# A change to a kernel

A Trainium2 kernel in raw Bass. Each change is traced through the code before it is run; then its result is given, and at the end why.

## The inputs

From the reference program:

~~~python
kernel_name = 'mk_gnn_resnorm_d4_gnn_r8_32de70'
~~~

The reference program's inputs, by name, type and shape:

~~~text
x: float32 [6250, 128]
src: int32 [206250]
dst: int32 [206250]
edge_type_32: int32 [206250]
edge_weight: float32 [206250]
edge_weight1: float32 [206250, 1]
L0_gnn_W_msg_1: float32 [128, 128]
L0_gnn_b_msg_1: float32 [128]
L0_gnn_W_msg_2: float32 [128, 128]
L0_gnn_b_msg_2: float32 [128]
L0_gnn_W_msg_3: float32 [128, 128]
L0_gnn_b_msg_3: float32 [128]
L0_gnn_W_att_1: float32 [256, 1]
L0_gnn_b_att_1: float32 [1]
L0_gnn_W_att_2: float32 [256, 1]
L0_gnn_b_att_2: float32 [1]
L0_gnn_W_att_3: float32 [256, 1]
L0_gnn_b_att_3: float32 [1]
L0_gnn_W_c1: float32 [256, 128]
L0_gnn_b_c1: float32 [128]
L0_gnn_W_c2: float32 [128, 128]
L0_gnn_b_c2: float32 [128]
L1_gnn_W_proj: float32 [128, 128]
L1_gnn_w_edge: float32 [256]
L1_gnn_ln_gamma: float32 [128]
L1_gnn_ln_beta: float32 [128]
L2_gnn_weight: float32 [8, 128, 128]
L2_gnn_w_comp: float32 [32, 8]
L2_gnn_loop_weight: float32 [128, 128]
L2_gnn_h_bias: float32 [128]
L3_gnn_W: float32 [128, 128]
L3_gnn_b: float32 [128]
L3_gnn_gamma: float32 [128]
L3_gnn_beta: float32 [128]
~~~

## The kernel

This version passes the check below. Parts that the changes do not touch are left out, as marked.

~~~python
from contextlib import ExitStack
import numpy as np
import concourse.bass as bass
from concourse import mybir
F32 = mybir.dt.float32
BF16 = mybir.dt.bfloat16
I32 = mybir.dt.int32
U16 = mybir.dt.uint16
U8 = mybir.dt.uint8
U32 = mybir.dt.uint32
ALU = mybir.AluOpType
ACT = mybir.ActivationFunctionType
AX = mybir.AxisListType
P = 128
# ... lines 15 to 17 left out
WIN = 32
# ... lines 19 to 21 left out
GRP = 4
# ... lines 23 to 27 left out
HALF = WIN // 2
# ... lines 29 to 44 left out
RELS, BASES = 32, 8
# ... lines 46 to 54 left out
def bcast_mid(ap, n):
    return ap.unsqueeze(1).to_broadcast([ap.shape[0], n, ap.shape[1]])
# ... lines 57 to 76 left out
def on(ins, sem, value):
    if not isinstance(value, int) or value > 0:
        ins.wait_op(sem, value, "sem-ge")
    return ins
# ... lines 81 to 98 left out
def scope(nc, ctx):
    def sb(name, shape, dt=F32):
        return ctx.enter_context(nc.sbuf_tensor(name, shape, dt))
    def ps(name, shape, dt=F32):
        return ctx.enter_context(nc.psum_tensor(name, shape, dt))
    def sem(name):
        return ctx.enter_context(nc.semaphore(name))
    return sb, ps, sem
# ... lines 107 to 109 left out
        def _(pool):
            pool.sem_clear(range(sh.first_sem, SEM_END))
def build_constants(nc, sh):
    with ExitStack() as ctx:
        sb, ps, sem = scope(nc, ctx)
        zeroed, ident_ok, iota_ok = sem("zeroed"), sem("ident_ok"), sem("iota_ok")
        placed = sem("placed")
        block = ctx.enter_context(nc.Block())
        @block.gpsimd
        def _(pool):
            build_identity(nc, pool, sh.ident, zeroed, ident_ok)
            pool.iota(sh.iota[:], pattern=[[1, WIN]], base=0, channel_multiplier=0,
                      allow_small_or_imprecise_dtypes=True)
            pool.memset(sh.ones[:], 1.0)
            pool.memset(sh.eps[:], LN_EPS)
            pool.memset(sh.zero[:], 0.0)
            pool.iota(sh.lane[:], pattern=[[1, 1]], base=0, channel_multiplier=1,
                      allow_small_or_imprecise_dtypes=True)
        @block.vector
        def _(v):
            v.memset(sh.place[:], 0.0).then_inc(placed, 1)
            v.wait_ge(placed, 1)
            v.wait_ge(ident_ok, 1)
            v.tensor_copy(sh.ident_bf[:], sh.ident[:])
            for k in range(4):
                for q in range(4):
                    rows = slice(WIN * k, WIN * k + WIN)
                    v.tensor_copy(sh.place[rows, q, WIN * q:WIN * q + WIN], sh.ident[rows, rows])
# ... lines 138 to 141 left out
def build_tiles_and_tables(nc, sh, w, packed, win_dram, slot_dram, need_dram, block_dram):
# ... lines 143 to 146 left out
    with ExitStack() as ctx:
        sb, ps, sem = scope(nc, ctx)
# ... lines 149 to 241 left out
        block = ctx.enter_context(nc.Block())
# ... lines 243 to 298 left out
        def _(pool):
# ... lines 300 to 325 left out
            for k in range(BCHUNKS):
                pool.indirect_dma_start(
                    out=edge_rows[:, k, :], out_offset=None,
                    in_=w["dst"].rearrange("(a b) -> a b", b=ROW),
                    in_offset=bass.IndirectOffsetOnAxis(ap=row_i[:, k:k + 1], axis=0),
# ... lines 331 to 334 left out
            for k in range(CHUNKS):
                pool.indirect_dma_start(
                    out=raw[:, k].rearrange("p a b -> p (a b)"), out_offset=None,
                    in_=packed.rearrange("t k e -> t (k e)"),
                    in_offset=bass.IndirectOffsetOnAxis(ap=tile_off[:, k:k + 1], axis=0),
# ... lines 340 to 476 left out
        def _(v):
# ... lines 478 to 486 left out
            def finish_batch(i):
# ... lines 488 to 490 left out
                v.tensor_tensor(biased, psC[:, 0:BN].rearrange("p (j f) -> p j f", f=D),
                                bcast_mid(b3_row, BT), ALU.add).then_inc(biased_ok, 1)
                at_least(v, stored[b], 16 * (i // 2))
                terms = psC[:, BN:BN + 6 * BT].rearrange("p (j s k) -> p j s k", s=2, k=3)
                then(v.tensor_tensor(src_part, terms[:, :, 0, :], bcast_mid(b_att, BT), ALU.add))
# ... lines 496 to 500 left out
            def convert(k):
# ... lines 502 to 505 left out
                then(v.tensor_scalar(clipped, rel, 0.0, float(HALF - 1), op0=ALU.max, op1=ALU.min))
                then(v.tensor_tensor(rel, rel, clipped, ALU.is_equal))
                then(v.scalar_tensor_tensor(out=inside, in0=rel, scalar=FAR, in1=clipped,
                                            op0=ALU.mult, op1=ALU.add))
                then(v.tensor_tensor(near, inside, bcast_last(lift[:, chunks], P), ALU.add))
                then(v.tensor_scalar(inside, inside, -FAR, None, op0=ALU.add))
# ... lines 512 to 535 left out
            for k in range(BCHUNKS):
                then(v.tensor_scalar(less, edge_rows[:, k, :], thr_col[:, k:k + 1], 0.0,
                                     op0=ALU.is_lt, op1=ALU.add, accum_out=partial[:, k:k + 1]))
            v.wait_ge(const, 2)
            then(v.scalar_tensor_tensor(out=bound[:, 0:BCHUNKS], in0=row_f, scalar=float(ROW),
                                        in1=partial, op0=ALU.mult, op1=ALU.add))
# ... lines 542 to 546 left out
            then(v.tensor_scalar(edge_i[:, 1, :], ps_next, float(P - 1), None, op0=ALU.add))
# ... lines 548 to 552 left out
            then(v.tensor_tensor(npair, npair, some, ALU.mult))
            v.sem_inc(npair_ok, 1)
            then(v.tensor_scalar(cut, cut, 0.0, None, op0=ALU.is_gt))
            v.tensor_tensor(per_block[:, :, 0], cut, some, ALU.mult)
# ... lines 557 to 568 left out
            then(v.scalar_tensor_tensor(out=tile_f, in0=spare, scalar=float(TCOLS), in1=tile_f,
                                        op0=ALU.mult, op1=ALU.add))
            then(v.tensor_scalar(tile_f, tile_f, float(TILES), None, op0=ALU.min))
            v.tensor_copy(tile_off, tile_f).then_inc(off_ok, 1)
            then(v.scalar_tensor_tensor(out=block_f, in0=spare, scalar=-float(BCHUNKS * P), in1=block_of,
                                        op0=ALU.mult, op1=ALU.add))
            then(v.tensor_copy(block_i, block_f))
            v.tensor_scalar(base, block_f, float(HALF), None, op0=ALU.mult)
            then(v.tensor_scalar(odd_i, block_i, 1, None, op0=ALU.bitwise_and))
            then(v.tensor_copy(odd, odd_i))
            v.tensor_scalar(lift, odd, float(HALF), -FAR, op0=ALU.mult, op1=ALU.add)
            then(v.tensor_tensor(win_f, block_f, odd, ALU.subtract))
            then(v.tensor_scalar(win_f, win_f, 0.5, None, op0=ALU.mult))
# ... lines 582 to 591 left out
            then(v.tensor_scalar(last_i, last_i, float(PERIOD - 1), None, op0=ALU.is_equal))
            then(v.scalar_tensor_tensor(out=last_i, in0=turn_i, scalar=1.0, in1=last_i,
                                        op0=ALU.add, op1=ALU.mult))
            then(v.tensor_scalar(slot_i, tile_t, RING - 1, None, op0=ALU.bitwise_and))
            then(v.tensor_tensor(slot_i, slot_i, last_i, ALU.add))
# ... lines 597 to 599 left out
            then(v.tensor_scalar(last_i, last_i, float(APART_AT), None, op0=ALU.is_equal))
            then(v.scalar_tensor_tensor(out=last_i, in0=turn_i, scalar=float(RING + 2 - APART_AT % RING),
                                        in1=last_i, op0=ALU.add, op1=ALU.mult))
            then(v.tensor_tensor(slot_i, slot_i, last_i, ALU.add))
# ... lines 604 to 606 left out
            v.tensor_scalar(need_t[:], need_i, 1.0, float(GATHERS), op0=ALU.add,
# ... lines 608 to 615 left out
            v.tensor_scalar(free_i, ps_t[0:1, 0:GATHERS], 3.0, None, op0=ALU.add).then_inc(free_ok, 1)
# ... lines 617 to 712 left out
def windows_of(eng, nc, sh, name, row=None):
    return Table(eng, nc, f"{name}_window", sh.win_all if row is None else row, WINDOWS - 1)
def slots_of(eng, nc, sh, name, row=None, ahead=False):
# ... lines 716 to 735 left out
def gather_rows(pool, sh, layer, table, rows, slot_free):
    for g in range(GATHERS):
        if g >= RING_GROUPS:
            pool.wait_ge(slot_free, g - RING_GROUPS + 1)
        for t in range(GRP * g, GRP * g + GRP):
            if gathered_on_pool(layer, t):
                pool.indirect_dma_start(
                    out=rows[:, slot_of(t), :], out_offset=None, in_=table[:, :],
                    in_offset=bass.IndirectOffsetOnAxis(ap=sh.src_all[:, t:t + 1], axis=0),
# ... lines 745 to 806 left out
def pace_gathers(sp, sh, layer, used, slot_free, rows_ready, helper, w, scalar_rows=None):
# ... lines 808 to 825 left out
def add_up(v, sh, windows, out, summed, added, i, m, rows=P, width=AROW):
    n = group(i, m)
    into = windows.of(m)
    done, before = plus(v, n, 1), plus(v, n, 0)
    for u, window in enumerate(into):
# ... lines 831 to 833 left out
        ins = v.tensor_tensor(to, to, out[0:rows, m % 2, u, 0:width], ALU.add)
        if u == 0:
            on(ins, summed, done)
        else:
            on(ins, added[u - 1], done)
        ins.then_inc(added[u], 1)
class RelRows:
# ... lines 841 to 843 left out
    def load(self, act, sh, hotT_ok, n, m):
        at_least(act, hotT_ok, n - 3)
        pairs = sh.rel_rows[bass.ds(n * GRP, GRP), :].rearrange("(a t) e -> a (t e)", a=1)
        act.dma_start(self.rows[:, m % 4, :], pairs.to_broadcast([WIN, GRP * P])).then_inc(self.landed[m % 4], 16)
# ... lines 848 to 850 left out
class Turned:
    def __init__(self, sb, name, v, sh, rel, z_mm, hotT_ok):
        self.buf = sb(f"{name}_hotT", [WIN, 2, GRP * P], BF16)
        self.sh, self.rel, self.z_mm, self.hotT_ok = sh, rel, z_mm, hotT_ok
    def make(self, v, i, m):
# ... lines 856 to 858 left out
        on(v.tensor_scalar(self.buf[:, m % 2, :], self.rel.rows[:, m % 4, :], self.sh.lane[0:WIN, 0:1], None,
                           op0=ALU.is_equal), self.z_mm, two_ago).then_inc(self.hotT_ok, 1)
def attention_edges(nc, sh, w):
    with ExitStack() as ctx:
        sb, ps, sem = scope(nc, ctx)
        rows = sb("rows0", [P, SLOTS, TROW])
        helper = RowByRow(sb, sem, "l0", sh.table, rows)
# ... lines 866 to 874 stand in the diff
        hotT_ok, z_mm, z_ready = sem("hotT_ok"), sem("z_mm"), sem("z_ready")
        relu_ok, a_ready, hot_ok = sem("relu_ok"), sem("a_ready"), sem("hot_ok")
# ... lines 877 to 881 left out
        block = ctx.enter_context(nc.Block())
        ACT_ZERO = WINDOWS // 3 * AROW
        @block.sync
        def _(sp):
            wide.load(sp, sh)
            pace_gathers(sp, sh, 0, summed, slot_free, rows_ready, helper, w)
        @block.gpsimd
        def _(pool):
            gather_rows(pool, sh, 0, sh.table, rows, slot_free)
        @block.scalar
        def _(act):
            def weights(n, m):
# ... lines 894 to 896 left out
                act.activation(zr[:, b], z[:, b], ACT.Relu).then_inc(relu_ok, 1)
                act.wait_ge(relu_ok, n + 1)
                at_least(act, s_ready, n - 1)
                act.activation(a[:, b], zr[:, b], ACT.Exp).then_inc(a_ready, 1)
            slots = slots_of(act, nc, sh, "l0act", wide.slot)
            needs = Needs(act, nc, "l0act_need", sh.need_all)
            def take_terms(i, m):
# ... lines 904 to 908 left out
                at_least(act, z_mm, n - 1)
                act.wait_ge(rows_ready, need)
# ... lines 911 to 916 stand in the diff
            take_terms(None, 0)
            take_terms(None, 1)
            act.copy(sh.acc[:, 0:ACT_ZERO],
                     sh.zero[:, 0:1].to_broadcast([P, ACT_ZERO])).then_inc(zeroed, 1)
            weights(0, 0)
            @each_group(act)
            def _(i, m):
                n = group(i, m)
                weights(n + 1, m + 1)
                take_terms(i, m + 2)
                rel.load(act, sh, hotT_ok, n + 4, m + 4)
# ... lines 928 to 949 left out
            def _(i, m):
                terms(i, m + 1)
                n, b = group(i, m), m % 2
                found = slots.of(m, overtaken=True)
                pe.wait_ge(s_ready, n + 1)
                at_least(pe, added[GRP - 1], n - 1)
                for u, slot in enumerate(found):
                    mm = pe.matmul(out[:, b, u, 0:AROW], S[:, b, u].rearrange("p k d -> p (k d)"),
                                   flat[:, bass.ds(slot * TROW, AROW)], start=True, stop=True)
                mm.then_inc(summed, 1)
        @block.vector
        def _(v):
            windows = windows_of(v, nc, sh, "l0", wide.win)
            v.wait_ge(wide.landed, 32)
            def hot(i, m):
# ... lines 965 to 971 stand in the diff
                now = plus(v, n, 1)
                at_least(v, relu_ok, plus(v, n, -1))
                on(v.tensor_reduce(z[:, b], zps[:, b, 0:9 * GRP].rearrange("p (u s k) -> p u k s", s=3, k=3),
                                   axis=AX.X, op=ALU.add), z_mm, now).then_inc(z_ready, 1)
            def weigh(i, m):
# ... lines 977 to 979 left out
                on(v.tensor_tensor(S[:, b, :, 0:3, :],
                                   S[:, b, :, 3:4, :].to_broadcast([P, GRP, 3, WIN]),
                                   a[:, b].unsqueeze(3).to_broadcast([P, GRP, 3, WIN]),
# ... lines 983 to 988 stand in the diff
            scores(None, 0)
            weigh(None, 0)
            @each_group(v)
            def _(i, m):
                hot(i, m + 1)
                scores(i, m + 1)
                turned.make(v, i, m + 2)
                if not (i is None and m == 0):
                    add_up(v, sh, windows, out, summed, added, i, m - 1)
                if m % 4 == 0:
                    windows.load(i, m)
                weigh(i, m + 1)
            add_up(v, sh, windows, out, summed, added, None, GROUPS - 1)
class Chain:
    def __init__(self, eng, sem, turn=0, per_turn=0, base=0):
        self.eng, self.sem, self.start, self.per_turn = eng, sem, turn * per_turn + base, per_turn
# ... lines 1005 to 1012 left out
class Norm:
# ... lines 1014 to 1030 left out
    def apply(self, v, chain, y, turn):
        v.wait_ge(self.std_ok, turn + 1)
        chain.then(v.reciprocal(self.rstd[:], self.std[:]))
        for j in range(BT):
            ins = v.tensor_scalar(y[:, j, :], y[:, j, :], self.mean_var[:, j, 0:1],
                                  self.rstd[:, j:j + 1], op0=ALU.subtract, op1=ALU.mult)
# ... lines 1037 to 1050 left out
def set_zero(pool, sh, cols):
    return pool.tensor_copy(cols, sh.zero[0:cols.shape[0], 0:1].to_broadcast(list(cols.shape)))
def finish_attention(nc, sh, w):
    with ExitStack() as ctx:
        sb, ps, sem = scope(nc, ctx)
# ... lines 1056 to 1067 left out
        psA, psB, psC, psD = (ps(f"ps1{c}", [P, 1024]) for c in "ABCD")
# ... lines 1069 to 1077 left out
        block = ctx.enter_context(nc.Block())
# ... lines 1079 to 1091 left out
            def _(i, more):
                if more:
                    sp.wait_ge(x_T, i + 1)
                    sp.dma_start(x_rows, batch_rows(sh.xpad, i + 1)).then_inc(x_in, 16)
                sp.wait_ge(x1_ok, i + 1)
                sp.dma_start(batch_rows(sh.x1, i), y).then_inc(x1_out, 16)
            sp.wait_ge(x1_out, 16 * BATCHES)
        @block.gpsimd
        def _(pool):
            pool.wait_ge(inv_ok, 1)
            @each_batch(pool)
            def _(i):
                pool.wait_ge(norm_ok, i + 1)
                set_zero(pool, sh, sh.acc[0:2 * WIN, bass.ds(i * BW * AROW, BW * AROW)]).then_inc(cleared, 1)
                pool.wait_ge(cleared, i + 1)
# ... lines 1107 to 1164 left out
        def _(act):
            act.wait_ge(params, PARAMS)
            def first_part(i):
                act.wait_ge(hn, i + 1)
                act.copy(hnT[:], psB[:, 0:BN]).then_inc(hn_sb, 1)
# ... lines 1170 to 1173 left out
            def _(i, more):
                norm.scalar(act, sh, i)
                if more:
                    first_part(i + 1)
                act.wait_ge(h_mm, i + 1)
                at_least(act, stored, 16 * i)
                act.copy(table[:, :, 0:D], tiles_of(psB[:, 0:BN])).then_inc(feat_ok, 1)
                act.wait_ge(feat_ok, i + 1)
                act.wait_ge(terms_ok, i + 1)
                act.dma_start(batch_rows(sh.table1, i), table[:]).then_inc(stored, 16)
            act.wait_ge(stored, 16 * BATCHES)
        @block.vector
        def _(v):
# ... lines 1187 to 1195 left out
            once.then(v.scalar_tensor_tensor(out=inv[0:3 * WIN, :], in0=inv[0:3 * WIN, :],
                                             scalar=1.0 / 3.0, in1=inv_deg[0:3 * WIN, :],
                                             op0=ALU.mult, op1=ALU.mult))
# ... lines 1199 to 1202 left out
            def normalise_sums(i):
                at_least(v, hn, i)
                v.tensor_tensor(normed[:], window_slice(sh.acc, i * BW, AROW, BW)[0:3 * WIN, :, 0:D],
                                bcast_last(inv[0:3 * WIN, bass.ds(i * BW, BW)], D),
                                ALU.mult).then_inc(norm_ok, 1)
# ... lines 1208 to 1215 left out
            def _(i, more):
# ... lines 1217 to 1220 left out
                chain.then(v.tensor_tensor(y, tiles_of(psD[:, 0:BN]), bcast_mid(b_c2[:], BT), ALU.add))
# ... lines 1222 to 1248 left out
def softmax_edges(nc, sh, w):
    with ExitStack() as ctx:
        sb, ps, sem = scope(nc, ctx)
        rows = sb("rows1", [P, SLOTS, TROW])
# ... lines 1253 to 1259 stand in the diff
        leaky = sb("leaky1", [P, 2, GRP])
        a = sb("a1", [P, 2, GRP])
        w_all = sb("w_all1", [P, TCOLS])
# ... lines 1263 to 1268 stand in the diff
        w_in, top_ok, top_all, shift_link = sem("w_in"), sem("top_ok"), sem("top_all"), sem("shift_link")
        hotT_ok, z_mm, z_ok = sem("hotT_ok"), sem("z_mm"), sem("z_ok")
# ... lines 1271 to 1276 left out
        block = ctx.enter_context(nc.Block())
        @block.sync
        def _(sp):
            sp.dma_start(w_all[:], sh.w_dram).then_inc(w_in, 16)
            wide.load(sp, sh)
            pace_gathers(sp, sh, 1, summed, slot_free, rows_ready, helper, w)
            sp.wait_ge(w_in, 16)
        @block.gpsimd
        def _(pool):
            pool.wait_ge(top_ok, 1)
            pool.partition_all_reduce(top_both[:], top[:], P, bass.bass_isa.ReduceOp.max
                                      ).then_inc(top_all, 1)
            gather_rows(pool, sh, 1, sh.table1, rows, slot_free)
        @block.scalar
        def _(act):
# ... lines 1292 to 1299 left out
            def take_terms(i, m):
# ... lines 1301 to 1305 left out
                at_least(act, z_mm, n - 1)
                act.wait_ge(rows_ready, need)
# ... lines 1308 to 1313 stand in the diff
            take_terms(None, 0)
            take_terms(None, 1)
            weights(0, 0)
            @each_group(act)
            def _(i, m):
                n = group(i, m)
                weights(n + 1, m + 1)
                take_terms(i, m + 2)
                rel.load(act, sh, hotT_ok, n + 4, m + 4)
# ... lines 1323 to 1344 left out
            def _(i, m):
                terms(i, m + 1)
                n, b = group(i, m), m % 2
                found = slots.of(m, overtaken=True)
                pe.wait_ge(s_ready, n + 1)
                pe.wait_ge(ws_ok, n + 1)
                at_least(pe, added[GRP - 1], n - 1)
                for u, slot in enumerate(found):
                    mm = pe.matmul(out[0:2 * WIN, b, u, 0:AROW], S[:, b, u].rearrange("p k d -> p (k d)"),
                                   flat[:, bass.ds(slot * TROW, AROW)], start=True, stop=True)
                mm.then_inc(summed, 1)
        @block.vector
        def _(v):
            windows = windows_of(v, nc, sh, "l1", wide.win)
            v.wait_ge(wide.landed, 32)
            def scores(i, m):
# ... lines 1361 to 1364 left out
                v.tensor_reduce(pairs, zps[:, b, 0:3 * GRP].rearrange("p (u s) -> p u s", s=3),
                                axis=AX.X, op=ALU.add).then_inc(z_ok, 1)
            def leak(i, m):
# ... lines 1368 to 1371 left out
                on(v.scalar_tensor_tensor(out=leaky[:, b], in0=pairs, scalar=SLOPE, in1=pairs,
                                          op0=ALU.mult, op1=ALU.max), z_ok, now).then_inc(z_ready, 1)
            def hot(i, m):
                n, b = group(i, m), m % 2
# ... lines 1376 to 1382 stand in the diff
                                   ALU.mult), hot_ok, now).then_inc(ws_ok, 1)
            def weigh(i, m):
                n, b = group(i, m), m % 2
                now = plus(v, n, 1)
                on(v.tensor_tensor(S[:, b, :, 0, :], one_hots[:, b], bcast_last(a[:, b], WIN), ALU.mult),
                   a_ready, now).then_inc(s_ready, 1)
            v.tensor_reduce(top[:], sh.terms1[:].rearrange("p c k -> p k c"), axis=AX.X,
# ... lines 1390 to 1392 left out
            once.then(v.tensor_tensor(top[:, 0:1], top_both[:, 0:1], top_both[:, 1:2], ALU.add))
            once.then(v.scalar_tensor_tensor(out=top[:, 1:2], in0=top[:, 0:1], scalar=SLOPE,
                                             in1=top[:, 0:1], op0=ALU.mult, op1=ALU.max))
            once.then(v.tensor_scalar(sh.minus_shift[:], top[:, 1:2], -1.0, SHIFT_MARGIN,
                                      op0=ALU.mult, op1=ALU.add))
# ... lines 1398 to 1403 stand in the diff
            weigh(None, 0)
            @each_group(v)
            def _(i, m):
                scores(i, m + 1)
                hot(i, m + 1)
                leak(i, m + 1)
                turned.make(v, i, m + 2)
                if not (i is None and m == 0):
                    add_up(v, sh, windows, out, summed, added, i, m - 1, 2 * WIN)
                if m % 4 == 0:
                    windows.load(i, m)
                weigh(i, m + 1)
            add_up(v, sh, windows, out, summed, added, None, GROUPS - 1, 2 * WIN)
            last = Chain(v, far_link)
            last.then(v.tensor_scalar(far[:], sh.rel_all[:, 0:PAIRS], 0.0, NO_EDGE,
                                      op0=ALU.is_lt, op1=ALU.mult))
            last.then(v.tensor_tensor(far[:], far[:], z_all[:, 0:PAIRS], ALU.add))
            v.tensor_reduce(sh.best[:], far[:], axis=AX.X, op=ALU.max)
# ... lines 1422 to 1430 left out
def finish_softmax(nc, sh, w):
    with ExitStack() as ctx:
        sb, ps, sem = scope(nc, ctx)
# ... lines 1434 to 1441 left out
        deg = ps("deg2", [P, NODE_TILES])
# ... lines 1443 to 1451 left out
        block = ctx.enter_context(nc.Block())
# ... lines 1453 to 1471 left out
        def _(pool):
            pool.partition_all_reduce(best_all[:], sh.best[:], P, bass.bass_isa.ReduceOp.max
                                      ).then_inc(best_ok, 1)
        @block.tensor
        def _(pe):
            for q in range(4):
                col = sh.acc[WIN:2 * WIN, :].rearrange("p (c q f) -> p c q f", q=4, f=AROW)[:, :, q, D]
                mm = pe.matmul(deg[:], sh.place[WIN:2 * WIN, q, :], col, start=q == 0, stop=q == 3)
            mm.then_inc(deg_mm, 1)
        @block.scalar
        def _(act):
# ... lines 1483 to 1494 left out
            def clear(k):
                cols = slice(k * BW * AROW, (k + 1) * BW * AROW)
                act.copy(sh.acc[:, cols], sh.zero[:, 0:1].to_broadcast([P, BW * AROW])).then_inc(cleared, 1)
# ... lines 1498 to 1516 left out
        def _(v):
            once = Chain(v, small_link)
            v.wait_ge(best_ok, 1)
            v.scalar_tensor_tensor(out=score[:], in0=best_all[:], scalar=SLOPE, in1=best_all[:],
                                   op0=ALU.mult, op1=ALU.max).then_inc(score_ok, 1)
            v.wait_ge(small_ok, 1)
            once.then(v.tensor_scalar(small[:], small[:], 1e-6, None, op0=ALU.mult))
# ... lines 1524 to 1534 left out
            def divide_and_add(i):
                rows = rows_of(i)
                v.wait_ge(piece_in[piece_of[i]], GATHERED)
                chain.then(v.tensor_scalar(den[:, rows], sums[:, rows, D], small[:, 0:1], None, op0=ALU.add))
                chain.then(v.reciprocal(inv[:, rows], den[:, rows]))
                for c in range(BT * i, BT * i + BT):
                    ins = v.scalar_tensor_tensor(out=sums[:, c, 0:D], in0=sums[:, c, 0:D],
                                                 scalar=inv[:, c:c + 1], in1=x_all[:, c, :],
                                                 op0=ALU.mult, op1=ALU.add)
# ... lines 1544 to 1548 left out
            def prepare(i):
                rows = rows_of(i)
                invert_root(0, i)
                v.scalar_tensor_tensor(out=away[:, rows], in0=moments[0][:, rows, 0], scalar=-1.0,
                                       in1=std[0][:, rows], op0=ALU.mult, op1=ALU.mult).then_inc(root_ok, 1)
            def scale_and_shift(i):
                y = sums[:, rows_of(i), 0:D]
                v.wait_ge(normed, i + 1)
                chain.then(v.tensor_tensor(y, y, bcast_mid(gamma[:], BT), ALU.mult))
                v.tensor_tensor(y, y, bcast_mid(beta[:], BT), ALU.add).then_inc(shifted, 1)
            def add_input(i):
                rows = rows_of(i)
                v.wait_ge(gelu_ok, i + 1)
                chain.then(v.tensor_tensor(x_all[:, rows, :], sums[:, rows, 0:D], x_all[:, rows, :], ALU.add))
                moments_of(1, i, x_all[:, rows, :])
            def normalise(i):
                invert_root(1, i)
                for c in range(BT * i, BT * i + BT):
                    ins = v.tensor_scalar(x_all[:, c, :], x_all[:, c, :], moments[1][:, c, 0:1],
                                          std[1][:, c:c + 1], op0=ALU.subtract, op1=ALU.mult)
# ... lines 1569 to 1583 left out
def relation_edges(nc, sh, w):
    with ExitStack() as ctx:
        sb, ps, sem = scope(nc, ctx)
        rows, still = sb("rows2", [P, SLOTS, D]), sb("still2", [P, 2, GRP, D])
        helper = RowByRow(sb, sem, "l2", sh.x2, rows)
        one_hot = sb("one_hot2", [P, GRP, HALF])
        S = sb("S2", [P, 2, GRP, BASES, HALF])
        types, type_hot = sb("types2", [GRP * RELS, 4, P]), sb("type_hot", [GRP * RELS, 2, P], BF16)
# ... lines 1592 to 1604 stand in the diff
        type_ok, coef_mm, coef_ok, s_ready = sem("type_ok"), sem("coef_mm"), sem("coef_ok"), sem("s_ready")
        based, T_ok, summed, hot_ok = (sem(n) for n in ("based", "T_ok", "summed", "hot_ok"))
        plain_ok, split_ok, parts_ok = sem("plain_ok"), sem("split_ok"), sem("parts_ok")
        added = [sem(f"added{u}") for u in range(GRP)]
        block = ctx.enter_context(nc.Block())
        PARAMS = (2 + GRP) * 16
        assert GRP * RELS == P
        def load_types(act, n, j):
            at_least(act, type_ok, n - 3)
            pair_types = sh.type_rows[bass.ds(n * GRP, GRP), :]
            act.dma_start(types[:, j % 4, :],
                          pair_types.unsqueeze(1).to_broadcast([GRP, RELS, P])).then_inc(types_in[j % 4], 16)
        @block.sync
        def _(sp):
            sp.dma_start(w_base[:], w["L2_gnn_weight"].rearrange("b d f -> d b f")).then_inc(params, 16)
            sp.wait_ge(comp_zero, 1)
            for u in range(GRP):
                sp.dma_start(comp[RELS * u:RELS * u + RELS, BASES * u:BASES * u + BASES],
                             w["L2_gnn_w_comp"]).then_inc(params, 16)
            sp.dma_start(n_all[:], sh.n_dram).then_inc(params, 16)
            pace_gathers(sp, sh, 2, taken, slot_free, rows_ready, helper, w)
            sp.wait_ge(params, PARAMS)
        @block.gpsimd
        def _(pool):
            for u in range(GRP):
                at_least(pool, rel_ok, u)
                pool.iota(rel_id[RELS * u:RELS * u + RELS, :], pattern=[[1, 1]], base=0,
                          channel_multiplier=1, allow_small_or_imprecise_dtypes=True).then_inc(rel_ok, 1)
            gather_rows(pool, sh, 2, sh.x2, rows, slot_free)
        @block.scalar
        def _(act):
            slots, needs = slots_of(act, nc, sh, "l2"), Needs(act, nc, "l2_need", sh.need_all)
            flat = rows[:].rearrange("p r c -> p (r c)")
            def take_rows(i, m):
# ... lines 1639 to 1643 left out
                act.wait_ge(rows_ready, need)
                at_least(act, based, n - 1)
# ... lines 1646 to 1651 stand in the diff
            take_rows(None, 1)
            @each_group(act, EVEN_FIRST)
            def _(i, m):
                n = group(i, m)
                act.wait_ge(based, n + 1)
                if m % 2 == 0 and not (i is None and m < 4):
                    act.wait_ge(summed, halves(i, m) - 1)
                for u in range(GRP):
                    ins = act.copy(T[:, m // 2 % 2, :, m % 2, u, :],
                                   per_base[:, m % 2, u, :].rearrange("p (b d) -> p b d", d=HALF))
                ins.then_inc(T_ok, 1)
                load_types(act, n + 4, m)
                take_rows(i, m + 2)
# ... lines 1665 to 1667 left out
        def _(pe):
            def coefficients(n, b):
                pe.wait_ge(type_ok, n + 1)
                at_least(pe, coef_ok, n)
                pe.matmul(coef_ps[:], type_hot[:, b, :], comp_parts[:].rearrange("p s k -> p (s k)"), start=True,
                          stop=True).then_inc(coef_mm, 1)
            def over_bases(n, b):
                pe.wait_ge(T_ok, n + 1)
                at_least(pe, added[GRP - 1], n - 3)
                for k in range(BASES):
                    mm = pe.matmul(summed_ps[:, b, 0:2 * GRP * HALF], w_base[:, k, :],
                                   T[:, b, k].rearrange("p g u d -> p (g u d)"),
                                   start=k == 0, stop=k == BASES - 1)
# ... lines 1681 to 1699 left out
        def _(v):
            blocks = Table(v, nc, "l2_block", sh.block_all, BLOCKS - 1)
            def type_one_hot(i, m):
                two_ago = plus(v, group(i, m), -1)
                v.wait_ge(types_in[m % 4], fours(i, m) * 16 + 16)
                on(v.tensor_scalar(type_hot[:, m % 2], types[:, m % 4, :], rel_id[:, 0:1], None,
                                   op0=ALU.is_equal), coef_mm, two_ago).then_inc(type_ok, 1)
            def add_blocks(i, m):
# ... lines 1708 to 1711 left out
                for u, window in enumerate(into):
                    to = window_slice(sh.acc, window, HALF)
                    if u == 0:
                        at_least(v, added[GRP - 1], before)
                    at = HALF * (GRP * (m % 2) + u)
                    ins = v.tensor_tensor(to, to, summed_ps[:, m // 2 % 2, at:at + HALF], ALU.add)
                    if u == 0:
                        on(ins, summed, done)
                    else:
                        on(ins, added[u - 1], last)
                    ins.then_inc(added[u], 1)
            def weigh(i, m):
                n, b = group(i, m), m % 2
# ... lines 1725 to 1745 stand in the diff
            v.sem_inc(parts_ok, 1)
            type_one_hot(None, 0)
            @each_group(v, EVEN_FIRST)
            def _(i, m):
                weigh(i, m)
                type_one_hot(i, m + 1)
                if not (i is None and m < 4):
                    add_blocks(i, m - 4)
                if m % 4 == 3:
                    blocks.load(i, m - 3)
# ... lines 1756 to 1759 left out
def finish_relations(nc, sh, w):
    with ExitStack() as ctx:
        sb, ps, sem = scope(nc, ctx)
# ... lines 1763 to 1769 left out
        psA, psB, psC, psD = (ps(f"ps3{c}", [P, 1024]) for c in "ABCD")
# ... lines 1771 to 1777 left out
        block = ctx.enter_context(nc.Block())
        @block.sync
        def _(sp):
            rows = sh.x2.rearrange("(c p) f -> p c f", p=P)
            sp.dma_start(x_all[:, 0:BT, :], rows[:, 0:BT, :]).then_inc(first_in, 16)
            sp.dma_start(w_loop[:], w["L2_gnn_loop_weight"]).then_inc(params, 16)
            sp.dma_start(w3[:], w["L3_gnn_W"]).then_inc(params, 16)
            sp.dma_start(bias[:], row_of(w["L2_gnn_h_bias"])).then_inc(params, 16)
            sp.dma_start(x_all[:, BT:NODE_TILES, :], rows[:, BT:NODE_TILES, :]).then_inc(rest_in, 16)
            @each_batch(sp)
            def _(i):
                sp.wait_ge(x3_kept, i + 1)
                sp.dma_start(batch_rows(sh.x3, i), x_all[:, bass.ds(i * BT, BT), :]).then_inc(x3_out, 16)
            sp.wait_ge(x3_out, 16 * BATCHES)
# ... lines 1792 to 1806 left out
            def _(i, more):
                if more:
                    set_apart(i + 1)
                clear(i)
                pool.wait_ge(x3_ok, i + 1)
                pool.tensor_copy(x_all[:, bass.ds(i * BT, BT), :], y).then_inc(x3_kept, 1)
# ... lines 1813 to 1845 left out
        def _(act):
            act.wait_ge(deg_ok, 1)
            act.activation(root[:], deg[:], ACT.Sqrt).then_inc(root_ok, 1)
            def copy_sums(i):
                at_least(act, mixed, i)
                act.copy(sums[:], sh.acc[:, bass.ds(i * BN, BN)]).then_inc(sums_ok, 1)
# ... lines 1852 to 1854 left out
            def _(i, more):
# ... lines 1856 to 1860 left out
                act.copy(x3T[:], psC[:, 0:BN]).then_inc(x3T_sb, 1)
# ... lines 1862 to 1871 left out
        def _(v):
            once = Chain(v, setup)
            once.then(v.tensor_scalar(deg[:], sh.weight_sum[:], 1.0, None, op0=ALU.add))
# ... lines 1875 to 1878 left out
            v.tensor_tensor(sh.dinv[:], root[:], above[:], ALU.mult).then_inc(dinv_ok, 1)
# ... lines 1880 to 1887 left out
            def _(i, more):
# ... lines 1889 to 1893 left out
                chain.then(v.tensor_tensor(y, tiles_of(psB[:, 0:BN]), bcast_mid(bias[:], BT), ALU.add))
# ... lines 1895 to 1897 left out
                chain.then(v.scalar_tensor_tensor(out=y, in0=y, scalar=0.0, in1=x_rows,
                                                  op0=ALU.max, op1=ALU.add))
# ... lines 1900 to 1905 left out
def convolution_edges(nc, sh, w):
    with ExitStack() as ctx:
        sb, ps, sem = scope(nc, ctx)
        rows = sb("rows3", [P, SLOTS, D])
# ... lines 1910 to 1919 stand in the diff
        added = [sem(f"added{u}") for u in range(GRP)]
        block = ctx.enter_context(nc.Block())
        @block.sync
        def _(sp):
            sp.dma_start(w_all[:], sh.w_dram).then_inc(w_in, 16)
            pace_gathers(sp, sh, 3, summed, slot_free, rows_ready, helper, w, scalar_rows)
            sp.wait_ge(w_in, 16)
        @block.gpsimd
        def _(pool):
# ... lines 1929 to 1934 stand in the diff
            slots, needs = slots_of(pe, nc, sh, "l3"), Needs(pe, nc, "l3_need", sh.need_all)
            @each_group(pe)
            def _(i, m):
# ... lines 1938 to 1948 left out
                mm.then_inc(summed, 1)
        @block.vector
# ... lines 1951 to 1962 stand in the diff
            weigh(None, 0)
            @each_group(v)
            def _(i, m):
                weigh(i, m + 1)
                if not (i is None and m == 0):
                    add_up(v, sh, windows, out, summed, added, i, m - 1, WIN, D)
                if m % 4 == 0:
                    windows.load(i, m)
            add_up(v, sh, windows, out, summed, added, None, GROUPS - 1, WIN, D)
def finish_convolution(nc, sh, w, result):
    with ExitStack() as ctx:
        sb, ps, sem = scope(nc, ctx)
# ... lines 1975 to 1981 left out
        total = ps("total4", [P, 2, 512])
# ... lines 1983 to 1987 left out
        block = ctx.enter_context(nc.Block())
# ... lines 1989 to 1999 left out
            def _(i, more):
                sp.wait_ge(done, i + 1)
                if more:
                    sp.dma_start(batch_rows(result, i), y[:, bass.ds(i * BT, BT), :]).then_inc(stored, 16)
# ... lines 2004 to 2008 left out
        def _(pool):
            pool.affine_select(out=real[:], in_=sh.ones[:, 0:1], compare_op=ALU.is_gt, fill=0.0,
                               base=N - FULL * P, pattern=[[0, 1]], channel_multiplier=-1
                               ).then_inc(real_ok, 1)
        @block.tensor
        def _(pe):
            for k, (of, ready) in enumerate(((y, y_ok), (own, squared))):
                @staggered(pe)
                def _(i, more):
                    pe.wait_ge(ready, i + 1)
                    for j in range(BT):
                        row = of[:, bass.ds(i * BT + j, 1), :].rearrange("p a f -> p (a f)")
                        mm = pe.matmul(total[:, k, 0:D], sh.ones[:], row,
                                       start=isinstance(i, int) and i + j == 0,
                                       stop=not more and j == BT - 1)
                    mm.then_inc(total_ok, 1)
        @block.scalar
        def _(act):
            @each_batch(act)
            def _(i):
                rows = bass.ds(i * BT, BT)
                act.wait_ge(centred, i + 1)
                act.activation(own[:, rows, :], y[:, rows, :], ACT.Square).then_inc(squared, 1)
            act.wait_ge(var_in, 1)
            act.activation(scale[:], scale[:], ACT.Sqrt, bias=sh.eps[:, 0:1]).then_inc(root_ok, 1)
            @each_batch(act)
            def _(i):
                norm.scalar(act, sh, i)
        @block.vector
        def _(v):
            def mask_padding(chain, i):
                if isinstance(i, int) and i > 0:
                    chain.then(v.tensor_scalar(y[:, FULL, :], y[:, FULL, :], real[:, 0:1], None,
                                               op0=ALU.mult))
# ... lines 2043 to 2045 left out
            def _(i, more):
                chain = Chain(v, link1, i, 3)
                rows = bass.ds(i * BT, BT)
                v.wait_ge(first_in if isinstance(i, int) and i == 0 else rest_in, GATHERED)
                chain.then(v.tensor_tensor(y[:, rows, :], y[:, rows, :], own[:, rows, :], ALU.add))
                chain.then(v.tensor_tensor(y[:, rows, :], y[:, rows, :],
                                           bcast_last(sh.dinv[:, rows], D), ALU.mult))
                chain.then(v.tensor_tensor(y[:, rows, :], y[:, rows, :], bcast_mid(bias[:], BT), ALU.add))
                chain.close()
                mask_padding(chain, i)
                v.sem_inc(y_ok, 1)
            once = Chain(v, link2)
            v.wait_ge(total_ok, BATCHES)
            once.then(v.tensor_scalar(mean[:], total[:, 0, 0:D], 1.0 / N, None, op0=ALU.mult))
            @staggered(v)
            def _(i, more):
                chain = Chain(v, link3, i, 1)
                rows = bass.ds(i * BT, BT)
                chain.then(v.tensor_tensor(y[:, rows, :], y[:, rows, :], bcast_mid(mean[:], BT),
                                           ALU.subtract))
                chain.close()
                mask_padding(chain, i)
                v.sem_inc(centred, 1)
            v.wait_ge(total_ok, 2 * BATCHES)
            v.tensor_scalar(scale[:], total[:, 1, 0:D], 1.0 / N, None, op0=ALU.mult).then_inc(var_in, 1)
            v.wait_ge(root_ok, 1)
            once.then(v.reciprocal(scale[:], scale[:]))
            once.then(v.tensor_tensor(scale[:], scale[:], gamma[:], ALU.mult))
            v.wait_ge(x_in, 16)
            @each_batch(v)
            def _(i):
                chain = Chain(v, link4, i, 3 + NORM_LINKS)
                rows = y[:, bass.ds(i * BT, BT), :]
                chain.then(v.tensor_tensor(rows, rows, bcast_mid(scale[:], BT), ALU.mult))
                chain.then(v.tensor_tensor(rows, rows, bcast_mid(beta[:], BT), ALU.add))
                chain.then(v.scalar_tensor_tensor(out=rows, in0=rows, scalar=0.0,
                                                  in1=x3[:, bass.ds(i * BT, BT), :],
                                                  op0=ALU.max, op1=ALU.add))
                norm.vector(v, chain, rows, i)
                v.sem_inc(done, 1)
                chain.close()
def build(nc, w, result):
    def dram(name, shape, dt=F32):
        return nc.dram_tensor(name, shape, dt, kind="Internal").ap()
    with ExitStack() as ctx:
        sb, _, _ = scope(nc, ctx)
        sh = Shared()
        _, _, sem = scope(nc, ctx)
        sh.rows_in = sem("rows_in")
        sh.fetched = [sem(f"fetched{k}") for k in range(CHUNKS)]
        sh.gathered = [sem(f"gathered{q}") for q in range(RING_GROUPS)]
        sh.first_sem = sh.gathered[-1].num + 1
        sh.win_all, sh.slot_all = sb("win_all", [1, TCOLS], U8), sb("slot_all", [1, TCOLS], U8)
        sh.need_all, sh.free_all = sb("need_all", [1, TCOLS // GRP], U16), sb("free_all", [1, 408], I32)
        sh.block_all = sb("block_all", [1, TCOLS], U16)
        sh.ident_bf = sb("ident_bf", [P, P], BF16)
        sh.ident, sh.iota, sh.ones = sb("ident", [P, P]), sb("iota", [P, WIN]), sb("ones", [P, P])
        sh.eps, sh.place = sb("eps", [P, 1]), sb("place", [P, 4, P])
        sh.zero = sb("zero", [P, 1])
        sh.src_all, sh.rel_all = sb("src_all", [P, TILES], I32), sb("rel_all", [P, TCOLS], BF16)
        sh.rel_half = sb("rel_half", [P, TCOLS], BF16)
        sh.lane = sb("lane", [P, 1])
        sh.minus_shift, sh.best = sb("minus_shift", [P, 1]), sb("best_edge", [P, 1])
        sh.weight_sum, sh.dinv = sb("weight_sum", [P, NODE_TILES]), sb("dinv", [P, NODE_TILES])
        sh.acc = sb("acc", [P, WINDOWS * AROW])
        sh.xpad, sh.x1, sh.x2, sh.x3 = (dram(n, (NPAD, D)) for n in ("xpad", "x1", "x2", "x3"))
        sh.table, sh.table1 = dram("table0", (NPAD, TROW)), dram("table1_rows", (NPAD, TROW))
        sh.table3 = dram("table3_rows", (NPAD, D))
# ... lines 2114 to 2116 left out
        sh.win_wide, sh.slot_wide = dram("win_wide", (TCOLS,), I32), dram("slot_wide", (TCOLS,), I32)
        sh.type_rows, sh.rel_rows = dram("types_tiled", (TCOLS, P)), dram("rel_tiled", (TCOLS, P), BF16)
        sh.w_dram, sh.n_dram = dram("weights_tiled", (P, TCOLS)), dram("norms_tiled", (P, TCOLS))
# ... lines 2120 to 2153 left out
~~~

## The check

Each version is built for the chip and then run in the instruction-level simulator with its race detector on. The run must end, and the outputs must be finite and agree with the reference within bounds. A version can fail by a data race, a semaphore race, a deadlock, NaN or inf, wrong values, a read of memory that it has not written, or a refusal by the build. The simulator fills memory that was never written with NaN and refuses most reads of bytes that still belong to an earlier tile.

## Change 1, to the kernel above

~~~diff
--- before.py
+++ after.py
@@ -866,9 +866,13 @@
         flat = rows[:].rearrange("p r c -> p (r c)")
         flat_bf = flat.bitcast(BF16)
         S = sb("S0", [P, 2, GRP, 4, WIN])
-        z, zr, a = (sb(name, [P, 2, GRP, 3]) for name in ("z0", "zr0", "a0"))
+        z, zr = (sb(name, [P, 2, GRP, 3]) for name in ("z0", "zr0"))
         out = ps("out0", [P, 2, GRP, 256])
         zps = ps("zps0", [P, 2, 512])
+        beside = ps("beside0", [P, 512])
+        lanes = beside[:, 0:WIN]
+        a = beside[:, WIN:WIN + 6 * GRP].rearrange("p (b u k) -> p b u k", b=2, k=3)
+        lanes_ok = sem("lanes_ok")
         terms_of = sb("terms_of0", [P, 2, GRP, 9], BF16)
         taken = sem("taken")
         slot_free, rows_ready = sem("slot_free"), sem("rows_ready")
@@ -911,6 +915,7 @@
                 for u, slot in enumerate(found):
                     ins = act.copy(terms_of[:, b, u, :], flat_bf[:, bass.ds(slot * (2 * TROW) + 2 * (D + 1), 9)])
                 ins.then_inc(taken, 1)
+            act.copy(lanes, sh.iota[:]).then_inc(lanes_ok, 1)
             for n in range(4):
                 rel.load(act, sh, hotT_ok, n, n)
             act.wait_ge(wide.landed, 32)
@@ -965,7 +970,7 @@
                 n, b = group(i, m), m % 2
                 two_ago = plus(v, n, -1)
                 on(v.tensor_tensor(S[:, b, :, 3, :], bcast_last(sh.rel_all[:, bass.ds(n * GRP, GRP)], WIN),
-                                   bcast_mid(sh.iota[:], GRP), ALU.is_equal),
+                                   bcast_mid(lanes, GRP), ALU.is_equal),
                    summed, two_ago).then_inc(hot_ok, 1)
             def scores(i, m):
                 n, b = group(i, m), m % 2
@@ -983,6 +988,7 @@
                                    ALU.mult), a_ready, now).then_inc(s_ready, 1)
             for m in range(2):
                 turned.make(v, None, m)
+            v.wait_ge(lanes_ok, 1)
             hot(None, 0)
             v.memset(sh.acc[:, ACT_ZERO:], 0.0).then_inc(zeroed, 1)
             v.wait_ge(zeroed, 2)
@@ -1253,7 +1259,6 @@
         helper = RowByRow(sb, sem, "l1", sh.table1, rows)
         flat = rows[:].rearrange("p r c -> p (r c)")
         flat_bf = flat.bitcast(BF16)
-        one_hots = sb("one_hot1", [P, 2, GRP, WIN])
         S = sb("S1", [P, 2, GRP, 2, WIN])
         z_all = sb("z_all1", [P, TCOLS])
         far = sb("far1", [P, PAIRS])
@@ -1263,6 +1268,10 @@
         top, top_both = sb("top1", [P, 2]), sb("top_both", [P, 2])
         out = ps("out1", [P, 2, GRP, 256])
         zps = ps("zps1", [P, 2, 512])
+        beside = ps("beside1", [P, 512])
+        lanes = beside[:, 0:WIN]
+        one_hots = beside[:, WIN:WIN + 2 * GRP * WIN].rearrange("p (b u d) -> p b u d", b=2, d=WIN)
+        lanes_ok = sem("lanes_ok")
         terms_of = sb("terms_of1", [P, 2, GRP, 3], BF16)
         taken = sem("taken")
         slot_free, rows_ready = sem("slot_free"), sem("rows_ready")
@@ -1308,6 +1317,7 @@
                 for u, slot in enumerate(found):
                     ins = act.copy(terms_of[:, b, u, :], flat_bf[:, bass.ds(slot * (2 * TROW) + 2 * (D + 1), 3)])
                 ins.then_inc(taken, 1)
+            act.copy(lanes, sh.iota[:]).then_inc(lanes_ok, 1)
             for n in range(4):
                 rel.load(act, sh, hotT_ok, n, n)
             act.wait_ge(wide.landed, 32)
@@ -1376,7 +1386,7 @@
                 now, two_ago = plus(v, n, 1), plus(v, n, -1)
                 tiles = bass.ds(n * GRP, GRP)
                 on(v.tensor_tensor(one_hots[:, b], bcast_last(sh.rel_all[:, tiles], WIN),
-                                   bcast_mid(sh.iota[:], GRP), ALU.is_equal),
+                                   bcast_mid(lanes, GRP), ALU.is_equal),
                    s_ready, two_ago).then_inc(hot_ok, 1)
                 at_least(v, summed, two_ago)
                 on(v.tensor_tensor(S[:, b, :, 1, :], one_hots[:, b], bcast_last(w_all[:, tiles], WIN),
@@ -1398,6 +1408,7 @@
             for m in range(2):
                 turned.make(v, None, m)
             v.wait_ge(w_in, 16)
+            v.wait_ge(lanes_ok, 1)
             scores(None, 0)
             hot(None, 0)
             leak(None, 0)
@@ -1592,13 +1603,16 @@
         rel_id = sb("rel_id", [GRP * RELS, 1])
         comp = sb("comp", [GRP * RELS, GRP * BASES])
         comp_parts = sb("comp_parts", [GRP * RELS, 3, GRP * BASES], BF16)
-        coef, plain = sb("coef", [P, GRP, BASES]), sb("plain", [P, GRP * BASES])
         T = sb("T2", [P, 2, BASES, 2, GRP, HALF])
         w_base = sb("w_base", [P, BASES, D])
         n_all = sb("n_all2", [P, TCOLS])
         per_base = ps("per_base", [P, 2, GRP, BASES * HALF])
         coef_ps = ps("coef_ps", [P, 3 * GRP * BASES])
         summed_ps = ps("summed_ps", [P, 2, 512])
+        beside = ps("beside2", [P, 512])
+        lanes, plain = beside[:, 0:HALF], beside[:, HALF:HALF + GRP * BASES]
+        coef = beside[:, HALF + GRP * BASES:HALF + 2 * GRP * BASES].rearrange("p (u k) -> p u k", k=BASES)
+        lanes_ok = sem("lanes_ok")
         params, rel_ok, comp_zero = sem("params"), sem("rel_ok"), sem("comp_zero")
         slot_free, rows_ready, taken = sem("slot_free"), sem("rows_ready"), sem("taken")
         types_in = [sem(f"types_in{s}") for s in range(4)]
@@ -1646,6 +1660,7 @@
                 for u, slot in enumerate(found):
                     ins = act.copy(still[:, b, u, :], flat[:, bass.ds(slot * D, D)])
                 ins.then_inc(taken, 1)
+            act.copy(lanes, sh.iota[:, 0:HALF]).then_inc(lanes_ok, 1)
             for n in range(4):
                 load_types(act, n, n)
             take_rows(None, 0)
@@ -1725,21 +1740,22 @@
                 tiles = bass.ds(n * GRP, GRP)
                 now, before, two_ago = (plus(v, n, k) for k in (1, 0, -1))
                 on(v.tensor_tensor(one_hot[:], bcast_last(sh.rel_half[:, tiles], HALF),
-                                   bcast_mid(sh.iota[:, 0:HALF], GRP), ALU.is_equal),
+                                   bcast_mid(lanes, GRP), ALU.is_equal),
                    s_ready, before).then_inc(hot_ok, 1)
-                on(v.tensor_reduce(plain[:], coef_ps[:].rearrange("p (s k) -> p k s", s=3), axis=AX.X, op=ALU.add),
+                on(v.tensor_reduce(plain, coef_ps[:].rearrange("p (s k) -> p k s", s=3), axis=AX.X, op=ALU.add),
                    coef_mm, now).then_inc(plain_ok, 1)
                 at_least(v, s_ready, before)
-                on(v.tensor_tensor(coef[:], plain[:].rearrange("p (u k) -> p u k", k=BASES),
+                on(v.tensor_tensor(coef, plain.rearrange("p (u k) -> p u k", k=BASES),
                                    bcast_last(n_all[:, tiles], BASES), ALU.mult),
                    plain_ok, now).then_inc(coef_ok, 1)
                 at_least(v, based, two_ago)
                 v.wait_ge(hot_ok, now)
                 on(v.tensor_tensor(S[:, b], one_hot[:].unsqueeze(2).to_broadcast([P, GRP, BASES, HALF]),
-                                   coef[:].unsqueeze(3).to_broadcast([P, GRP, BASES, HALF]), ALU.mult),
+                                   coef.unsqueeze(3).to_broadcast([P, GRP, BASES, HALF]), ALU.mult),
                    coef_ok, now).then_inc(s_ready, 1)
             v.memset(comp[:], 0.0).then_inc(comp_zero, 1)
             v.wait_ge(rel_ok, GRP)
+            v.wait_ge(lanes_ok, 1)
             v.wait_ge(params, PARAMS)
             split = Chain(v, split_ok)
             split_in_three(v, split.then, comp[:], comp_parts[:])
@@ -1910,10 +1926,13 @@
         helper = RowByRow(sb, sem, "l3", sh.table3, rows)
         scalar_rows = ScalarRows(sb, sem, "l3", sh.table3, rows)
         flat = rows[:].rearrange("p r c -> p (r c)")
-        one_hot = sb("one_hot3", [P, 2, GRP, WIN])
         S = sb("S3", [P, 2, GRP, WIN])
         w_all = sb("w_all3", [P, TCOLS])
         out = ps("out3", [P, 2, GRP, 256])
+        beside = ps("beside3", [P, 512])
+        lanes = beside[:, 0:WIN]
+        one_hot = beside[:, WIN:WIN + 2 * GRP * WIN].rearrange("p (b u d) -> p b u d", b=2, d=WIN)
+        lanes_ok = sem("lanes_ok")
         slot_free, rows_ready, w_in = sem("slot_free"), sem("rows_ready"), sem("w_in")
         link, s_ready = sem("link"), sem("s_ready")
         summed = sem("summed")
@@ -1929,6 +1948,7 @@
             gather_rows(pool, sh, 3, sh.table3, rows, slot_free)
         @block.scalar
         def _(act):
+            act.copy(lanes, sh.iota[:]).then_inc(lanes_ok, 1)
             scalar_rows.fetch(act, w, slot_free)
         @block.tensor
         def _(pe):
@@ -1951,12 +1971,13 @@
         def _(v):
             windows = windows_of(v, nc, sh, "l3")
             v.wait_ge(w_in, 16)
+            v.wait_ge(lanes_ok, 1)
             def weigh(i, m):
                 n, b = group(i, m), m % 2
                 now, two_ago = plus(v, n, 1), plus(v, n, -1)
                 tiles = bass.ds(n * GRP, GRP)
                 on(v.tensor_tensor(one_hot[:, b], bcast_last(sh.rel_all[:, tiles], WIN),
-                                   bcast_mid(sh.iota[:], GRP), ALU.is_equal),
+                                   bcast_mid(lanes, GRP), ALU.is_equal),
                    summed, two_ago).then_inc(link, 1)
                 on(v.tensor_tensor(S[:, b], one_hot[:, b], bcast_last(w_all[:, tiles], WIN), ALU.mult),
                    link, now).then_inc(s_ready, 1)
~~~

### Trace

1. The diff, hunk by hunk.
- Attention scope: `a` leaves SBUF. `beside0` [P,512] in PSUM holds `lanes` (columns 0–31) and `a` (32–55), and `lanes_ok` is new.
- Attention ACT: one copy of `sh.iota` into `lanes`.
- Attention DVE: `hot` reads `lanes`, with a wait before `hot(None, 0)`.
- Softmax scope: `one_hots` moves to `beside1` columns 32–287, and `lanes` is added. ACT copy, `hot` read and DVE wait follow.
- Relations: `plain` (16–47) and `coef` (48–79) move to `beside2`, with `lanes` in 0–15. ACT copy, `weigh` operands and DVE wait follow.
- Convolution: `one_hot` moves to `beside3` columns 32–287. ACT copy, wait and operand follow.

2. Is there PSUM space? Attention: `out0` is 2·4·256·4 = 8192 bytes, four banks. `zps0` is 4096 bytes, two banks. `beside0` is 2048 bytes, one bank. That makes seven of eight. Softmax is the same. In relations `per_base` is 2·4·128·4 = 4096 bytes, `coef_ps` is 384 bytes, `summed_ps` is 4096 and `beside2` is 2048; with whole-bank padding that is 2+1+2+1 = 6. Convolution has 4+1. Some scope lines are left out, so any further PSUM tensor there is not visible; the printed allocations fit.

3. Do the views fit? 32 + 6·4 = 56, 32 + 2·4·32 = 288, and 16 + 2·32 = 80, all within 512. The rearranges give [P,2,4,3], [P,2,4,32] and [P,4,8], matching the old shapes. `lanes`, `plain` and `coef` are now access patterns; the changed lines use them without `[:]`, and `bcast_mid` needs only `unsqueeze` and `shape`.

4. Are the operands legal? Every new PSUM write is fp32, from ACT (`lanes`, `a`) or DVE (`one_hots`, `plain`, `coef`, `one_hot`). The Trainium skill's PSUM page allows a VectorE instruction only one tensor input from PSUM.
- `hot`: `rel_all` in SBUF with `lanes` in PSUM.
- Attention `weigh`: `S[:, b, :, 3:4, :]` in SBUF with `a`.
- Softmax: `one_hots` with `w_all`, then `one_hots` with the SBUF `a1`.
- Relations: `lanes` with `rel_half`; the reduce has the single input `coef_ps`; `plain` with `n_all`; the SBUF `one_hot` with `coef`.
- Convolution: `lanes` with `rel_all`, then `one_hot` with `w_all`.

None has two. No GpSimd instruction or DMA in the changed lines touches the bank, and PE does not read it.

5. Who writes `lanes` before the first read? ACT does, once in each stage, `.then_inc(lanes_ok, 1)`. DVE waits for 1 before `hot(None, 0)`, before the softmax prologue, before the relation loop, and before the first convolution `weigh`. `sh.iota` was written in the constants block. Each wait has a single increment of a single semaphore.

6. Could the new waits form a cycle? In attention DVE runs `turned.make` for 0 and 1 before the wait; these need rows that ACT loads. ACT reaches the copy before `rel.load`, and the printed lines after it need nothing from it. In relations the copy precedes `load_types`, and the wait sits beside `params`, after `comp_zero` is raised, so SP is not held. In convolution the copy is the first ACT instruction. No wait on a later DVE event stands before any copy in the printed lines.

7. Can ACT writing `a` collide with DVE in bank `beside0`? This is the sharpest question, because a bank conflict counts even at different columns. The DVE accesses are `hot(n)` reading `lanes` and `weigh(n)` reading `a`. The ACT access is Exp(n) writing `a[:, b]`, behind `act.wait_ge(relu_ok, n + 1)`.
The body order on DVE is `hot(i, m + 1)`, `scores(i, m + 1)`, `turned.make`, `add_up`, `weigh(i, m + 1)`.

8. First trips. `hot(0)` reads `lanes`; `scores(0)` follows and raises `z_ready` to 1. Relu(0) reads `z`, which `scores(0)` writes. Its waiting line lies in the left-out lines 894 to 896, but it must exist for the relu to read finished data, and `z_ready` is the increment raised for it. Exp(0) follows relu(0) through `relu_ok`. DVE meets `weigh(0)` only with `a_ready` at 1, after Exp(0). Then `hot(1)` is issued after `weigh(0)`, and Exp(1) needs `z_ready` 2.

9. A middle trip, n = 7. Exp(7) needs `scores(7)`, issued after `hot(7)`, which is issued after `weigh(6)`. Does completion of `scores(7)` imply that `hot(7)` and `weigh(6)` finished? The skill's PSUM page calls the VectorE queue strict FIFO, and an increment fires on completion. The kernel relies on this for DVE groups too: `Norm.apply` writes each `y[:, j, :]` keeping only the last `ins`. The self-waits elsewhere are another matter. After Exp(7) begins, DVE may run `turned.make` on SBUF and `add_up` on `out0`, both outside this bank; the next access is `weigh(7)` on `a_ready` 8. Then `hot(8)` precedes `scores(8)`, which gates Exp(8). Bank accesses thus alternate strictly: hot, Exp, weigh, hot.

10. The last trip. The same order holds for the final prepared group: its `weigh` waits on its own Exp, and afterwards DVE does only `add_up`, on another bank.

11. Overwrite of `a[:, b]`: Exp(n) keeps `at_least(act, s_ready, n - 1)`, so `weigh(n-2)` has finished. This is unchanged by the move.

12. Are there conflicts in the other stages? In softmax, relations and convolution ACT touches the bank only for the copy; after `lanes_ok` only DVE does. Relation ACT reads `per_base`, and PE writes `coef_ps`, `per_base` and `summed_ps`. Unpadded, `beside2` would start at byte 8576, and the used part, to 8896, lies in bank 4, while the used columns of `summed_ps` half 1 end at 7040. Either layout keeps it apart.

13. Same-engine dependences for moved buffers: `plain_ok`, `coef_ok`, `hot_ok` and `link` still stand between writer and reader; `s_ready` still guards `coef` and softmax `one_hots`, and `summed` guards convolution `one_hot`. No wait was removed. `lanes_ok` comes from each scope's `sem`; the stage clear covers `range(sh.first_sem, SEM_END)`, with `SEM_END` left out.

14. Weighing. Values are unchanged fp32, and space and operand rules hold. The riskiest access is the Exp write of `a` in the bank where DVE reads `lanes`; `a_ready` before `weigh`, and `z_ready` raised by `scores` after `hot`, order it in both directions. The forecast is that the version passes, with left-out lines as the remaining doubt.

Verdict before the run: it passes the check (chance of passing: 86 in 100).

### Result

The version passed the check.

## Why change 1 passed

A near version deadlocked:

~~~text
DeadlockException: Deadlock detected!
simulate(): machine quiescent with 9 timeline(s) still parked — deadlock:
  Core 0: SP waits for PE, PE waits for DVE, DVE waits for ACT, ACT waits for SP.
  The program has branches, so an instruction said to be still to come may never run.
  Core 0: SP is stuck at I-104903 (EventSemaphore, just before kernel.py:798): summed (Sem214) is 0 and must be >= 1. PE I-157360 (Matmult, kernel.py:1969) would add 1, but comes 15 instructions after I-157318, where PE is stuck; 12 more instructions would add to it.
[cut]
~~~

From that version to this one:

~~~diff
--- before.py
+++ after.py
@@ -1949,8 +1949,6 @@
         @block.scalar
         def _(act):
+            act.copy(lanes, sh.iota[:]).then_inc(lanes_ok, 1)
             scalar_rows.fetch(act, w, slot_free)
-        @block.scalar
-        def _(act):
-            act.copy(lanes, sh.iota[:]).then_inc(lanes_ok, 1)
         @block.tensor
         def _(pe):
~~~

The place where it could most easily have broken is the convolution stage. DVE now stops at `v.wait_ge(lanes_ok, 1)` before its first `weigh`, and only ACT's copy raises `lanes_ok`. What keeps it right is that `act.copy(lanes, sh.iota[:]).then_inc(lanes_ok, 1)` stands ahead of `scalar_rows.fetch(act, w, slot_free)`.

The near version had that copy in a second `@block.scalar`, after the fetch. Its message gives the cycle: SP waits for PE (`summed` is 0 and must be at least 1), PE for DVE, DVE for ACT, ACT for SP. Likely ACT stood in the fetch on `slot_free`, which `pace_gathers` frees after `summed`, and DVE stood at `lanes_ok`; the printed part of the message names neither semaphore, and both function bodies are left out. Moving the copy first is the whole difference, so it cuts the edge from DVE to ACT; ACT may still wait for SP in the fetch.

The rule comes from the code and the message: one engine's stream runs in order, so an increment queued behind a wait that depends on its own consumer's later work, behind the consumer's wait for that increment, never comes.

The other risk was ACT writing `a` in the PSUM bank where DVE reads `lanes`. `a_ready` holds `weigh` behind Exp, and `z_ready`, raised by `scores` after `hot`, holds Exp back through Relu, if Relu waits for it in left-out lines 894 to 896. The simulator reported no fault; nothing shown says that it checks for bank conflicts at different columns, and no chip run is shown.

The trace in hindsight. Step 6 decided it: "In convolution the copy is the first ACT instruction." It did not say what the fetch waits for, and step 14 ranked the shared PSUM bank above this deadlock.

The recount agrees: 8192, 4096 and 384 bytes, seven banks in attention, 8896 and 7040.

Step 8 guessed the `z_ready` wait in left-out lines. Step 9 leaned on FIFO order, and its `Norm.apply` example has its increment in left-out lines. Steps 2 and 13 also met left-out lines. The pass settles that the PSUM space sufficed and, for the simulator only, that the semaphore clear did no harm. Whether it settles the order of the bank accesses at different columns is left open here, since nothing shown says that the simulator checks it.

To carry over. When a change makes one engine wait for a one-time setup write by another, check that the write is queued ahead of every wait of its engine that depends on the waiting engine's later work.
